# A change to a kernel

A Trainium2 kernel in raw Bass. Each change is traced through the code before it is run; then its result is given, and at the end why.

## The inputs

From the reference program:

~~~python
kernel_name = 'mk_conv_preact_d1_conv_nchw512_a931c7'
_drawn_inputs = setup_inputs
def setup_inputs(seed: int = 0):
    np.random.seed(seed)
    _w = jnp.asarray
    def _rec_inputs():
        import jax
        import jax.numpy as jnp
        _gk = jax.random.key(seed)
        x = -7.109e-05 + 0.9999 * jax.random.normal(jax.random.fold_in(_gk, 1), (8, 512, 128, 128), jnp.float32)
        return x
    x = _rec_inputs()
    def _L0_conv_setup():
        import jax, jax.numpy as jnp
        import numpy as np
        GROUPS = 32
        C = 512
        CG = C // GROUPS
        B, H, W = (8, 128, 128)
        EPS = 1e-05
        def _gn(x, w, b):
            m = jnp.mean(x, axis=(2, 3), keepdims=True)
            v = jnp.mean((x - m) ** 2, axis=(2, 3), keepdims=True)
            xn = (x - m) * jax.lax.rsqrt(v + EPS)
            return xn * w[None, :, None, None] + b[None, :, None, None]
        def _conv1x1(x, w, b):
            return jnp.einsum('nchw,oc->nohw', x, w) + b[None, :, None, None]
        key = jax.random.key(seed)
        ks = jax.random.split(key, 12)
        s = lambda k, shape: jax.random.normal(k, shape, dtype=jnp.float32) * 0.05
        return {'x': jax.random.normal(ks[0], (B, C, H, W), dtype=jnp.float32), 'w_cc': s(ks[1], (CG, 2 * CG)), 'b_cc': s(ks[2], (CG,)), 'gn1_w': jnp.ones((CG,), jnp.float32), 'gn1_b': jnp.zeros((CG,), jnp.float32), 'w_s1': s(ks[3], (CG, CG)), 'b_s1': s(ks[4], (CG,)), 'w_ph': s(ks[5], (CG, CG)), 'b_ph': s(ks[6], (CG,)), 'w_pw': s(ks[7], (CG, CG)), 'b_pw': s(ks[8], (CG,)), 'w_s3': s(ks[9], (CG, CG, 3, 3)), 'b_s3': s(ks[10], (CG,)), 'gn2_w': jnp.ones((CG,), jnp.float32), 'gn2_b': jnp.zeros((CG,), jnp.float32)}
    _L0_conv_all = _L0_conv_setup()
    _L0_conv_in = {k: v for k, v in _L0_conv_all.items() if k in ('w_cc', 'b_cc', 'gn1_w', 'gn1_b', 'w_s1', 'b_s1', 'w_ph', 'b_ph', 'w_pw', 'b_pw', 'w_s3', 'b_s3', 'gn2_w', 'gn2_b', )}
    del _L0_conv_all
    return {
        "x": x,
        "L0_conv_w_cc": _L0_conv_in["w_cc"],
        "L0_conv_b_cc": _L0_conv_in["b_cc"],
        "L0_conv_gn1_w": _L0_conv_in["gn1_w"],
        "L0_conv_gn1_b": _L0_conv_in["gn1_b"],
        "L0_conv_w_s1": _L0_conv_in["w_s1"],
        "L0_conv_b_s1": _L0_conv_in["b_s1"],
        "L0_conv_w_ph": _L0_conv_in["w_ph"],
        "L0_conv_b_ph": _L0_conv_in["b_ph"],
        "L0_conv_w_pw": _L0_conv_in["w_pw"],
        "L0_conv_b_pw": _L0_conv_in["b_pw"],
        "L0_conv_w_s3": _L0_conv_in["w_s3"],
        "L0_conv_b_s3": _L0_conv_in["b_s3"],
        "L0_conv_gn2_w": _L0_conv_in["gn2_w"],
        "L0_conv_gn2_b": _L0_conv_in["gn2_b"],
    }
def setup_inputs(seed=0):
    import zlib
    import numpy as np
    out = dict(_drawn_inputs(seed))
    spreads = {'L0_conv_gn1_w': (1.0, 0.2),
     'L0_conv_gn1_b': (0.0, 0.8),
     'L0_conv_gn2_w': (1.0, 0.6),
     'L0_conv_gn2_b': (0.0, 0.8)}
    factors = {'L0_conv_w_s1': 22.983,
     'L0_conv_b_s1': 8.0,
     'L0_conv_w_ph': 8.0,
     'L0_conv_b_ph': 8.0,
     'L0_conv_w_pw': 8.0,
     'L0_conv_b_pw': 8.0,
     'L0_conv_b_s3': 64.0}
    for name, (base, spread) in spreads.items():
        noise = np.random.default_rng([zlib.crc32(name.encode()), seed]).standard_normal(out[name].shape)
        drawn = base * np.exp(spread * noise) if base else spread * noise
        out[name] = jnp.asarray(drawn.astype(out[name].dtype))
    for name, factor in factors.items():
        out[name] = (out[name] * factor).astype(out[name].dtype)
    return out
~~~

## The kernel

This version passes the check below. Parts that the changes do not touch are left out, as marked.

~~~python
from contextlib import ExitStack
import concourse.bass as bass
from concourse import mybir
F32 = mybir.dt.float32
BF16 = mybir.dt.bfloat16
ALU = mybir.AluOpType
ACT = mybir.ActivationFunctionType
AX_X = mybir.AxisListType.X
P = 128
N, C, HT, W = 8, 512, 128, 128
CG = 16
RB = P // CG
NB = HT // RB
GROUPS = N * C // CG
PIX = HT * W
WP = W + 2
UNITS = GROUPS // 2
XS = 4
EPS = 1e-5
KW = 3
HALO = 2 * CG * KW
HALF = 2
BB = 4
RUN = (NB - 2) * WP + W
W_LOADS = 6
PER = 4
def conv_attention(nc, x, by_channel, wconv, same_channel, row_masks, halo_mask, out):
    x_g = x.rearrange("n (g c) (b r) w -> (n g) r c b w", c=CG, r=RB)
    out_g = out.rearrange("n (g c) (b r) w -> (n g) r c b w", c=CG, r=RB)
    with ExitStack() as ctx:
        def sb(name, shape, dt=F32):
            return ctx.enter_context(nc.sbuf_tensor(name, shape, dt))
        def psum(name, shape):
            return ctx.enter_context(nc.psum_tensor(name, shape, F32))
        def sem(name):
            return ctx.enter_context(nc.semaphore(name))
        xt = sb("xt", [P, XS, 2, NB, W])
        gated = sb("gated", [P, 2, 2, NB, WP])
        halo = sb("halo", [HALO, 2, 2, NB * WP])
        sp_buf = sb("sp_buf", [P, 4, NB, W])
        junk = sb("junk", [P, 3, NB * W], BF16)
        weights = sb("weights", [P, by_channel.shape[1]])
        whalo_in = sb("whalo_in", [HALO, CG])
        masks = sb("masks", [P, 3, RB])
        hmask = sb("hmask", [HALO, RB])
        mask_pix = sb("mask_pix", [P, RB])
        W_conv = sb("W_conv", [P, KW, P])
        w_part = sb("w_part", [P, 2, KW, P])
        W_halo = sb("W_halo", [HALO, P])
        W_s1h = sb("W_s1h", [P, P])
        W_s1w = sb("W_s1w", [P, P])
        W_rows = sb("W_rows", [P, P])
# ... lines 53 to 59 left out
        M_chan = sb("M_chan", [P, P])
        S_chan = sb("S_chan", [P, P])
        sums = sb("sums", [P, 2, 2, NB])
# ... lines 63 to 73 left out
        negm = sb("negm", [P, 4, 2])
# ... lines 75 to 81 left out
        cgate = sb("cgate", [P, 2, 2])
        kfac = sb("kfac", [P, 4, 2])
        consts = sb("consts", [P, 8])
        ssum2 = sb("ssum2", [P, 4, 2])
        share2 = sb("share2", [P, 4, 2])
        negm2 = sb("negm2", [P, 4])
        ssq2 = sb("ssq2", [P, 4])
        var2_e = sb("var2_e", [P, 4])
        rstd2 = sb("rstd2", [P, 4])
        scale2 = sb("scale2", [P, 4])
        bias2 = sb("bias2", [P, 4])
        conv_ps = psum("conv_ps", [P, 2, HALF * BB, W])
        norm_ps = psum("norm_ps", [P, 512])
        pos_ps = psum("pos_ps", [P, 512])
        gn2_ps = psum("gn2_ps", [P, 512])
        cw_ps = psum("cw_ps", [P, 512])
        w_in = sem("w_in")
        w_dve = sem("w_dve")
        w_pe = sem("w_pe")
        w_pool = sem("w_pool")
        x_in = [[sem(f"x_in{s}{j}") for j in range(2)] for s in range(XS)]
        halo_in = [[sem(f"halo_in{s}{j}") for j in range(2)] for s in range(2)]
        stored = [sem(f"stored{s}") for s in range(4)]
        sums_done = sem("sums_done")
        tot_done = sem("tot_done")
# ... lines 107 to 120 left out
        mod_done = sem("mod_done")
        conv_mm = sem("conv_mm")
        evac = sem("evac")
        mean2_mm = sem("mean2_mm")
        maxima_mm = sem("maxima_mm")
        negm2_done = sem("negm2_done")
        sq2_done = sem("sq2_done")
# ... lines 128 to 138 left out
        cgn = sem("cgn")
        cgate_done = sem("cgate_done")
        kfac_done = sem("kfac_done")
        def later(n, first):
            return not isinstance(n, int) or n >= first
        def real(u):
            return not isinstance(u, int) or 0 <= u < UNITS
        def turns(eng, body):
            first, last = 1, (UNITS - 4) // PER
            for t in range(-3, first * PER):
                body(t, t % PER)
            with eng.Fori(first, last) as turn:
                for q in range(PER):
                    body(turn * PER + q, q)
            for t in range(last * PER, UNITS + 1):
                body(t, t % PER)
# ... lines 155 to 160 left out
        wconv_rep = wconv_rep.rearrange("p (kw kh o) -> p kw kh o", kw=KW, kh=3)
        V = {n: vec[:, i:i + 1] for i, n in enumerate(_VECS)}
        MAXIMA = slice(2, 2 + 2 * RB)
        VAR2 = slice(2, 3)
        block = ctx.enter_context(nc.Block())
        @block.sync
        def _(sp):
            sp.dma_start(weights[:].rearrange("p k -> p () k"), by_channel.rearrange("c k -> c () k").to_broadcast(
                [CG, RB, by_channel.shape[1]])).then_inc(w_in, 16)
            hv = wconv.rearrange("c (kw kh o) -> (c kw) kh o", kw=KW, kh=3)
            sp.dma_start(whalo_in[0:HALO // 2, :], hv[:, 0, :]).then_inc(w_in, 16)
            sp.dma_start(whalo_in[HALO // 2:HALO, :], hv[:, 2, :]).then_inc(w_in, 16)
            sp.dma_start(S_chan[:, :], same_channel).then_inc(w_in, 16)
            sp.dma_start(masks[:], row_masks).then_inc(w_in, 16)
            sp.dma_start(hmask[:, :], halo_mask).then_inc(w_in, 16)
            def body(t, q):
                u, s = t - 1, (q - 1) % XS
                v, vs = t + 3, (q + 3) % XS
                h, hs = t + 1, (q + 1) % 2
                def group(rows, n):
                    size = CG * PIX
                    at = n * size if isinstance(n, int) else sp.snap(n * size)
                    first = rows[0, 0]
                    return [bass.AP(tensor=first.tensor, offset=at + r * W, ap=[list(d) for d in first.ap])
                            for r in range(RB)]
                def load(j):
                    if real(v):
                        come = group(x_g, 2 * v + j)
                        if later(v, XS):
                            sp.wait_ge(final, 2 * (v - XS) + j + 1)
                        for r in range(RB):
                            sp.dma_start(xt[r:P:RB, vs, j], come[r]).then_inc(x_in[vs][j], 16)
                def store(j):
                    if real(u):
                        g = 2 * (s % 2) + j
                        to = group(out_g, 2 * u + j)
                        sp.wait_ge(final, 2 * u + j + 1)
                        for r in range(RB):
                            sp.dma_start(to[r], sp_buf[r:P:RB, g]).then_inc(stored[g], 16)
                def halo_rows(j):
                    if real(h):
                        flat = gated[:, hs, j].rearrange("p b w -> p (b w)")
                        sp.wait_ge(mod_done, 2 * h + j + 1)
                        for side in range(2):
                            row = RB - 1 if side == 0 else 0
                            src = flat[row:P:RB, 0:NB * WP]
                            at = 0 if side == 0 else WP
                            shifts = bass.AP(tensor=src.tensor, offset=src.offset + at,
                                             ap=[list(src.ap[0]), [1, KW], [1, RUN]])
                            to = WP if side == 0 else 0
                            sp.dma_start(halo[side * CG * KW:(side + 1) * CG * KW, hs, j, to:to + RUN],
                                         shifts).then_inc(halo_in[hs][j], 16)
                load(0)
                store(0)
                halo_rows(0)
                halo_rows(1)
                load(1)
                store(1)
            turns(sp, body)
            for g in range(4):
                sp.wait_ge(stored[g], 16 * RB * (GROUPS // 4))
        @block.gpsimd
        def _(pool):
            nc.gpsimd.memset(M_all[:, :], 1.0 / (CG * PIX)).then_inc(w_pool, 1)
            for i, value in enumerate((-0.5, 1.0 / (NB * W), 1.0, EPS)):
                nc.gpsimd.memset(consts[:, 2 * i:2 * i + 2], value).then_inc(w_pool, 1)
            nc.gpsimd.memset(halo[:], 0.0).then_inc(w_pool, 1)
            pool.wait_ge(w_pool, 6)
            pool.wait_ge(w_in, 16 * W_LOADS)
            def rstd2_power(u, s, j):
                g = 2 * (s % 2) + j
# ... lines 232 to 269 left out
            def gate_products(u, s, j):
                d = s % 2
                if j == 0:
                    pool.wait_ge(ghr_done, u + 1)
                    pool.wait_ge(gates_done, 4 * u + 4)
                    if later(u, 2):
                        pool.wait_ge(conv_mm, 4 * (u - 2) + 4)
                nc.gpsimd.tensor_tensor(gated[:, d, j, :, 1:1 + W],
                                        gate_w[:, d, j].unsqueeze(1).to_broadcast([P, NB, W]),
                                        gate_hr[:, d, j].unsqueeze(2).to_broadcast([P, NB, W]),
                                        ALU.mult).then_inc(gp_done, 1)
# ... lines 281 to 307 left out
        @block.scalar
        def _(act):
            act.wait_ge(w_in, 16 * W_LOADS)
            act.wait_ge(w_pool, 6)
            def evacuate(u, s, h):
                j, k = h // 2, h % 2
                g = 2 * (s % 2) + j
                act.wait_ge(conv_mm, 4 * u + h + 1)
                if k == 0:
                    if later(u, 2):
                        act.wait_ge(stored[g], 8 * RB * (u - s % 2))
                nc.scalar.activation(sp_buf[:, g, k * 8:k * 8 + 8], conv_ps[:, h % 2], ACT.Identity,
                                     bias=V["b_s3"], accum_out=ssum2[:, g, k:k + 1]).then_inc(evac, 1)
            def square2(u, s, j):
                g = 2 * (s % 2) + j
                n = 2 * u + j
                if j == 0:
                    act.wait_ge(mean2_mm, 2 * u + 1)
                else:
                    act.wait_ge(mean2_mm, 2 * u + 2)
                if later(n, 4):
                    act.wait_ge(sig2, n - 3)
                nc.scalar.activation(share2[:, g], gn2_ps[:, 0:2], ACT.Copy, scale=-1.0,
                                     accum_out=negm2[:, g:g + 1]).then_inc(negm2_done, 1)
                act.wait_ge(negm2_done, n + 1)
                act.wait_ge(evac, 2 * n + 2)
                if later(n, 1):
                    act.wait_ge(sq2_done, n)
                nc.scalar.activation(junk[:, 2], sp_buf[:, g].rearrange("p b w -> p (b w)"), ACT.Square,
                                     bias=negm2[:, g:g + 1], accum_out=ssq2[:, g:g + 1]).then_inc(sq2_done, 1)
            def variance2(u, s, j):
                g = 2 * (s % 2) + j
                n = 2 * u + j
                act.wait_ge(var2_mm, n + 1)
                if later(n, 4):
                    act.wait_ge(rstd2_done, n - 3)
                nc.scalar.activation(var2_e[:, g:g + 1], gn2_ps[:, VAR2], ACT.Identity,
                                     bias=consts[:, 6:7]).then_inc(var2_done, 1)
            def spatial_gate(u, s, j):
                g = 2 * (s % 2) + j
                n = 2 * u + j
                act.wait_ge(rstd2_done, n + 1)
                if later(n, 4):
                    act.wait_ge(sig2, n - 3)
                nc.scalar.activation(scale2[:, g:g + 1], rstd2[:, g:g + 1], ACT.Copy,
                                     scale=V["gn2_w"]).then_inc(aff2, 1)
                act.wait_ge(aff2, 2 * n + 1)
                nc.scalar.activation(bias2[:, g:g + 1], negm2[:, g:g + 1], ACT.Identity,
                                     scale=scale2[:, g:g + 1], bias=V["gn2_b"]).then_inc(aff2, 1)
                act.wait_ge(aff2, 2 * n + 2)
                act.wait_ge(sq2_done, n + 1)
                flat = sp_buf[:, g].rearrange("p b w -> p (b w)")
                nc.scalar.activation(flat, flat, ACT.Sigmoid, scale=scale2[:, g:g + 1],
                                     bias=bias2[:, g:g + 1]).then_inc(sig2, 1)
            def body(t, q):
                a, sa = t + 1, (q + 1) % XS
                da = sa % 2
                b, sb_ = t - 1, (q - 1) % XS
                if real(b):
                    evacuate(b, sb_, 3)
                if real(a):
                    act.wait_ge(mean_mm, a + 1)
                    if later(a, 4):
# ... lines 371 to 377 left out
                        nc.scalar.activation(junk[:, j], xt[:, sa, j].rearrange("p b w -> p (b w)"), ACT.Square,
                                             bias=negm[:, sa, j:j + 1],
                                             accum_out=ssq[:, da, j:j + 1]).then_inc(sq_done, 1)
                if real(b):
                    square2(b, sb_, 1)
                if real(t):
                    evacuate(t, q, 0)
                if real(a):
                    pos = pos_ps[:, 0:2 * (NB + W)].rearrange("p (j n) -> p j n", j=2)
                    act.wait_ge(pos_mm, a + 1)
# ... lines 388 to 393 left out
                    for j in range(2):
                        nc.scalar.activation(gate_w[:, da, j], pos[:, j, NB:NB + W], ACT.Sigmoid,
                                             scale=rstd[:, sa, j:j + 1], bias=b_pos[:, 1:2]).then_inc(gates_done, 1)
                if real(b):
                    variance2(b, sb_, 1)
                if real(t):
                    evacuate(t, q, 1)
                if real(b):
                    spatial_gate(b, sb_, 1)
                if real(t):
                    square2(t, q, 0)
                if real(t):
                    evacuate(t, q, 2)
                    variance2(t, q, 0)
                    spatial_gate(t, q, 0)
                if real(a):
                    act.wait_ge(cgn, 9 * a + 9)
                    if later(a, 2):
                        act.wait_ge(kfac_done, a - 1)
# ... lines 413 to 415 left out
        def _(dve):
            made = [0]
            def link(ins):
                made[0] += 1
                ins.then_inc(w_dve, 1)
                dve.wait_ge(w_dve, made[0])
            dve.wait_ge(w_in, 16 * W_LOADS)
            def expand(dst, rep, mask, parts=P):
                link(nc.vector.tensor_tensor(dst.rearrange("p (o r) -> p o r", r=RB),
                                             rep.unsqueeze(2).to_broadcast([parts, CG, RB]),
                                             mask.unsqueeze(1).to_broadcast([parts, CG, RB]), ALU.mult))
            for kw in range(KW):
                expand(W_conv[:, kw], wconv_rep[:, kw, 1], masks[:, 1])
                for i, kh in enumerate((0, 2)):
                    expand(w_part[:, i, kw], wconv_rep[:, kw, kh], masks[:, kh])
                    link(nc.vector.tensor_tensor(W_conv[:, kw], W_conv[:, kw], w_part[:, i, kw], ALU.add))
            expand(W_halo[:, :], whalo_in[:, :], hmask[:, :], HALO)
            expand(W_s1h[:, :], ws1_rep[:, :], masks[:, 1])
            expand(W_ph[:, :], wph_rep[:, :], masks[:, 1])
            expand(W_pw[:, :], wpw_rep[:, :], masks[:, 1])
            expand(W_gmp[:, :], wcc_rep[:, 1], masks[:, 1])
            for dst, rep in ((W_s1w, ws1_rep[:, :]), (W_gap, wcc_rep[:, 0])):
                link(nc.vector.tensor_scalar(dst[:, :].rearrange("p (o r) -> p o r", r=RB),
                                             rep.unsqueeze(2).to_broadcast([P, CG, RB]), 1.0 / RB, None, ALU.mult))
            link(nc.vector.tensor_scalar(M_chan[:, :], S_chan[:, :], 1.0 / PIX, None, ALU.mult))
            link(nc.vector.tensor_scalar(mask_pix[:, :], masks[:, 1], float(PIX), None, ALU.mult))
            dve.wait_ge(w_pe, 1)
            link(nc.vector.tensor_copy(W_rows_m[:, :], pos_ps[:, 0:P]))
            link(nc.vector.tensor_copy(W_cols_m[:, :], pos_ps[:, P:2 * P]))
            link(nc.vector.tensor_scalar(W_rows[:, :], pos_ps[:, 0:P], 1.0 / W, None, ALU.mult))
            link(nc.vector.tensor_scalar(W_cols[:, :], pos_ps[:, P:2 * P], 1.0 / NB, None, ALU.mult))
            link(nc.vector.tensor_tensor(b_pos[:, :], pos_ps[:, 2 * P:2 * P + 2], vec[:, 4:6], ALU.add))
            for s in range(2):
                for col in (0, WP - 1):
                    link(nc.vector.memset(gated[:, s, :, :, col:col + 1], 0.0))
            def finish(u, s, j):
                g = 2 * (s % 2) + j
                n = 2 * u + j
# ... lines 454 to 460 left out
            def body(t, q):
# ... lines 462 to 487 left out
                def modulate(j):
                    if real(a):
                        dve.wait_ge(gp_done, 2 * a + j + 1)
                        nc.vector.scalar_tensor_tensor(gated[:, da, j, :, 1:1 + W], xt[:, sa, j],
                                                       negm[:, sa, j:j + 1], gated[:, da, j, :, 1:1 + W],
                                                       ALU.add, ALU.mult).then_inc(mod_done, 1)
                row_sums(0)
                if real(a):
# ... lines 496 to 540 left out
            turns(dve, body)
        @block.tensor
        def _(pe):
            pe.wait_ge(w_dve, 24)
            nc.tensor.matmul(pos_ps[:, 0:P], W_s1h[:, :], W_ph[:, :], start=True, stop=True)
            nc.tensor.matmul(pos_ps[:, P:2 * P], W_s1w[:, :], W_pw[:, :], start=True, stop=True)
            nc.tensor.matmul(pos_ps[:, 2 * P:2 * P + 1], W_ph[:, :], V["b_s1"], start=True, stop=True)
            nc.tensor.matmul(pos_ps[:, 2 * P + 1:2 * P + 2], W_pw[:, :], V["b_s1"], start=True,
                             stop=True).then_inc(w_pe, 1)
            pe.wait_ge(w_dve, 29)
            pe.wait_ge(w_pool, 6)
            pos = pos_ps[:, 0:2 * (NB + W)].rearrange("p (j n) -> p j n", j=2)
            def mm(ps, lhsT, rhs, start=True, stop=True):
                return nc.tensor.matmul(ps, lhsT, rhs, start=start, stop=stop)
            def body(t, q):
# ... lines 556 to 558 left out
                def mean():
                    if real(a):
                        pe.wait_ge(tot_done, a + 1)
                        if later(a, 1):
                            pe.wait_ge(var_done, a)
                        mm(norm_ps[:, 0:2], M_all[:, :], tot[:, da]).then_inc(mean_mm, 1)
                def maxima():
                    if real(a):
                        pe.wait_ge(mxx_done, a + 1)
                        if later(a, 1):
                            pe.wait_ge(ch_done, a)
                        mm(cw_ps[:, MAXIMA], M_chan[:, :], maxima_in[:, da]).then_inc(maxima_mm, 1)
                def mean2(u, s, j):
                    if real(u):
                        n = 2 * u + j
                        pe.wait_ge(evac, 2 * n + 2)
                        if later(n, 1):
                            pe.wait_ge(var2_done, n)
                        mm(gn2_ps[:, 0:2], M_chan[:, :], ssum2[:, 2 * (s % 2) + j]).then_inc(mean2_mm, 1)
                def var2(u, s, j):
                    if real(u):
                        g = 2 * (s % 2) + j
                        n = 2 * u + j
                        pe.wait_ge(sq2_done, n + 1)
                        pe.wait_ge(negm2_done, n + 1)
                        mm(gn2_ps[:, VAR2], M_chan[:, :], ssq2[:, g:g + 1]).then_inc(var2_mm, 1)
                def variance():
                    if real(a):
                        pe.wait_ge(sq_done, 2 * a + 2)
                        pe.wait_ge(negm_done, a + 1)
                        mm(norm_ps[:, 2:4], M_all[:, :], ssq[:, da]).then_inc(var_mm, 1)
                def positions():
                    if real(a):
                        pe.wait_ge(sums_done, 2 * a + 2)
                        pe.wait_ge(fold4_done, 2 * a + 2)
                        pe.wait_ge(negm_done, a + 1)
                        if later(a, 1):
                            pe.wait_ge(gates_done, 4 * a)
                        shift = negm[:, sa].unsqueeze(2)
                        mm(pos[:, :, 0:NB], W_rows[:, :], sums[:, da], stop=False)
                        mm(pos[:, :, 0:NB], W_rows_m[:, :], shift.to_broadcast([P, 2, NB]), start=False)
                        for i in range(4):
                            mm(pos[:, :, NB:NB + W], W_cols[:, :], fold4[:, da, :, i], start=i == 0, stop=False)
                        mm(pos[:, :, NB:NB + W], W_cols_m[:, :], shift.to_broadcast([P, 2, W]),
                           start=False).then_inc(pos_mm, 1)
                def channel():
                    if real(a):
                        pe.wait_ge(cin, 3 * a + 3)
                        pe.wait_ge(gmx_done, a + 1)
                        mm(cw_ps[:, 0:2], W_gap[:, :], gap_n[:, da], stop=False)
                        mm(cw_ps[:, 0:2], W_gmp[:, :], gmx_n[:, da], start=False).then_inc(ch_mm, 1)
                def conv(h, first, last):
                    if not real(t):
                        return
                    j, k = h // 2, h % 2
                    d = q % 2
                    if first == 0:
                        pe.wait_ge(mod_done, 2 * t + j + 1)
                        if later(4 * t + h, 2):
                            pe.wait_ge(evac, 4 * t + h - 1)
                    for i in range(first, last):
                        w, bank = i // 2, i % 2
                        band = (2 * k + bank) * BB
                        o = conv_ps[:, h % 2, bank * BB:(bank + 1) * BB]
                        if w < KW:
                            mm(o, W_conv[:, w], gated[:, d, j, band:band + BB, w:w + W],
                               start=w == 0, stop=False)
                        else:
                            if bank == 0:
                                pe.wait_ge(halo_in[d][j], 16 * (t - d) + 32)
                            rows = halo[:, d, j].rearrange("p (b w) -> p b w", w=WP)
                            ins = mm(o, W_halo[:, :], rows[:, band:band + BB, 0:W], start=False)
                    if last == 8:
                        ins.then_inc(conv_mm, 1)
                mean()
                conv(0, 0, 2)
                maxima()
                conv(0, 2, 4)
                mean2(b, sb_, 1)
                conv(0, 4, 7)
                variance()
                conv(0, 7, 8)
                positions()
                conv(1, 0, 1)
                var2(b, sb_, 1)
                conv(1, 1, 7)
                channel()
                conv(1, 7, 8)
                conv(2, 0, 3)
                mean2(t, q, 0)
                conv(2, 3, 8)
                conv(3, 0, 4)
                var2(t, q, 0)
                conv(3, 4, 8)
            turns(pe, body)
_VECS = ["b_cc", "gn1_w", "gn1_b", "b_s1", "b_ph", "b_pw", "b_s3", "gn2_w", "gn2_b"]
def kernel(**inputs):
    import numpy as np
    import concourse.bacc as bacc
    from concourse.bass_utils import run_bass_kernel_spmd
    def get(name):
        return np.asarray(inputs["L0_conv_" + name])
    r = np.arange(P) % RB
    o = np.arange(RB)
    same_channel = (np.arange(P)[:, None] // RB == np.arange(P)[None, :] // RB).astype(np.float32)
    row_masks = np.stack([o[None, :] == (r[:, None] + 1 - kh) for kh in range(3)], 1).astype(np.float32)
    halo_mask = np.zeros((HALO, RB), np.float32)
    halo_mask[:HALO // 2, 0] = 1
    halo_mask[HALO // 2:, RB - 1] = 1
    wconv = get("w_s3").transpose(1, 3, 2, 0).reshape(CG, KW * 3 * CG)
    arrays = {
        "x": np.asarray(inputs["x"]),
        "by_channel": np.concatenate([get("w_cc").reshape(CG, 2, CG).transpose(2, 1, 0).reshape(CG, 2 * CG),
                                      wconv, get("w_s1"), get("w_ph").T, get("w_pw").T,
                                      np.stack([get(n) for n in _VECS], 1)], 1),
        "wconv": wconv,
        "same_channel": same_channel,
        "row_masks": row_masks.reshape(P, 3 * RB),
        "halo_mask": halo_mask,
    }
    arrays = {f"in_{n}": np.ascontiguousarray(a) for n, a in arrays.items()}
    nc = bacc.Bacc("TRN2", target_bir_lowering=False, num_devices=1)
    t = {n[3:]: nc.dram_tensor(n, a.shape, mybir.dt.from_np(a.dtype), kind="ExternalInput").ap()
         for n, a in arrays.items()}
    out = nc.dram_tensor("out_0", (N, C, HT, W), F32, kind="ExternalOutput").ap()
    conv_attention(nc, t["x"], t["by_channel"], t["wconv"],
                   t["same_channel"], t["row_masks"], t["halo_mask"], out)
    res = run_bass_kernel_spmd(nc, [arrays], core_ids=[0])
    return res.results[0]["out_0"]
~~~

## The check

Each version is built for the chip and then run in the instruction-level simulator with its race detector on. The run must end, and the outputs must be finite and agree with the reference within bounds. A version can fail by a data race, a semaphore race, a deadlock, NaN or inf, wrong values, a read of memory that it has not written, or a refusal by the build. The simulator fills memory that was never written with NaN and refuses most reads of bytes that still belong to an earlier tile.

## Change 1, to the kernel above

~~~diff
--- before.py
+++ after.py
@@ -18,13 +18,14 @@
 XS = 4
 EPS = 1e-5
 KW = 3
-HALO = 2 * CG * KW
-HALF = 2
 BB = 4
-RUN = (NB - 2) * WP + W
-W_LOADS = 6
+BANKS = NB // BB
+PAIRS = RB // 2
+QUAD = 2 * CG
+ROW_TILE = P // 2
+W_LOADS = 3
 PER = 4
-def conv_attention(nc, x, by_channel, wconv, same_channel, row_masks, halo_mask, out):
+def conv_attention(nc, x, by_channel, same_channel, row_masks, out):
     x_g = x.rearrange("n (g c) (b r) w -> (n g) r c b w", c=CG, r=RB)
     out_g = out.rearrange("n (g c) (b r) w -> (n g) r c b w", c=CG, r=RB)
     with ExitStack() as ctx:
@@ -35,18 +36,14 @@
         def sem(name):
             return ctx.enter_context(nc.semaphore(name))
         xt = sb("xt", [P, XS, 2, NB, W])
-        gated = sb("gated", [P, 2, 2, NB, WP])
-        halo = sb("halo", [HALO, 2, 2, NB * WP])
+        gated = sb("gated", [P, 2, 2, NB + 2, WP])
         sp_buf = sb("sp_buf", [P, 4, NB, W])
         junk = sb("junk", [P, 3, NB * W], BF16)
         weights = sb("weights", [P, by_channel.shape[1]])
-        whalo_in = sb("whalo_in", [HALO, CG])
         masks = sb("masks", [P, 3, RB])
-        hmask = sb("hmask", [HALO, RB])
         mask_pix = sb("mask_pix", [P, RB])
         W_conv = sb("W_conv", [P, KW, P])
         w_part = sb("w_part", [P, 2, KW, P])
-        W_halo = sb("W_halo", [HALO, P])
         W_s1h = sb("W_s1h", [P, P])
         W_s1w = sb("W_s1w", [P, P])
         W_rows = sb("W_rows", [P, P])
@@ -82,15 +79,15 @@
         cgate = sb("cgate", [P, 2, 2])
         kfac = sb("kfac", [P, 4, 2])
         consts = sb("consts", [P, 8])
-        ssum2 = sb("ssum2", [P, 4, 2])
-        share2 = sb("share2", [P, 4, 2])
+        ssum2 = sb("ssum2", [P, 4, BANKS])
+        share2 = sb("share2", [P, 4, BANKS])
         negm2 = sb("negm2", [P, 4])
         ssq2 = sb("ssq2", [P, 4])
         var2_e = sb("var2_e", [P, 4])
         rstd2 = sb("rstd2", [P, 4])
         scale2 = sb("scale2", [P, 4])
         bias2 = sb("bias2", [P, 4])
-        conv_ps = psum("conv_ps", [P, 2, HALF * BB, W])
+        conv_ps = psum("conv_ps", [P, BANKS, BB, W])
         norm_ps = psum("norm_ps", [P, 512])
         pos_ps = psum("pos_ps", [P, 512])
         gn2_ps = psum("gn2_ps", [P, 512])
@@ -100,7 +97,6 @@
         w_pe = sem("w_pe")
         w_pool = sem("w_pool")
         x_in = [[sem(f"x_in{s}{j}") for j in range(2)] for s in range(XS)]
-        halo_in = [[sem(f"halo_in{s}{j}") for j in range(2)] for s in range(2)]
         stored = [sem(f"stored{s}") for s in range(4)]
         sums_done = sem("sums_done")
         tot_done = sem("tot_done")
@@ -139,6 +135,9 @@
         cgn = sem("cgn")
         cgate_done = sem("cgate_done")
         kfac_done = sem("kfac_done")
+        def row_partitions(r):
+            at = QUAD * (r // 2) + r % 2
+            return slice(at, QUAD * (r // 2 + 1), 2)
         def later(n, first):
             return not isinstance(n, int) or n >= first
         def real(u):
@@ -161,22 +160,16 @@
         wconv_rep = wconv_rep.rearrange("p (kw kh o) -> p kw kh o", kw=KW, kh=3)
         V = {n: vec[:, i:i + 1] for i, n in enumerate(_VECS)}
         MAXIMA = slice(2, 2 + 2 * RB)
-        VAR2 = slice(2, 3)
+        VAR2 = slice(BANKS, BANKS + 1)
         block = ctx.enter_context(nc.Block())
         @block.sync
         def _(sp):
-            sp.dma_start(weights[:].rearrange("p k -> p () k"), by_channel.rearrange("c k -> c () k").to_broadcast(
-                [CG, RB, by_channel.shape[1]])).then_inc(w_in, 16)
-            hv = wconv.rearrange("c (kw kh o) -> (c kw) kh o", kw=KW, kh=3)
-            sp.dma_start(whalo_in[0:HALO // 2, :], hv[:, 0, :]).then_inc(w_in, 16)
-            sp.dma_start(whalo_in[HALO // 2:HALO, :], hv[:, 2, :]).then_inc(w_in, 16)
+            sp.dma_start(weights[:, :], by_channel).then_inc(w_in, 16)
             sp.dma_start(S_chan[:, :], same_channel).then_inc(w_in, 16)
             sp.dma_start(masks[:], row_masks).then_inc(w_in, 16)
-            sp.dma_start(hmask[:, :], halo_mask).then_inc(w_in, 16)
             def body(t, q):
                 u, s = t - 1, (q - 1) % XS
                 v, vs = t + 3, (q + 3) % XS
-                h, hs = t + 1, (q + 1) % 2
                 def group(rows, n):
                     size = CG * PIX
                     at = n * size if isinstance(n, int) else sp.snap(n * size)
@@ -189,31 +182,16 @@
                         if later(v, XS):
                             sp.wait_ge(final, 2 * (v - XS) + j + 1)
                         for r in range(RB):
-                            sp.dma_start(xt[r:P:RB, vs, j], come[r]).then_inc(x_in[vs][j], 16)
+                            sp.dma_start(xt[row_partitions(r), vs, j], come[r]).then_inc(x_in[vs][j], 16)
                 def store(j):
                     if real(u):
                         g = 2 * (s % 2) + j
                         to = group(out_g, 2 * u + j)
                         sp.wait_ge(final, 2 * u + j + 1)
                         for r in range(RB):
-                            sp.dma_start(to[r], sp_buf[r:P:RB, g]).then_inc(stored[g], 16)
-                def halo_rows(j):
-                    if real(h):
-                        flat = gated[:, hs, j].rearrange("p b w -> p (b w)")
-                        sp.wait_ge(mod_done, 2 * h + j + 1)
-                        for side in range(2):
-                            row = RB - 1 if side == 0 else 0
-                            src = flat[row:P:RB, 0:NB * WP]
-                            at = 0 if side == 0 else WP
-                            shifts = bass.AP(tensor=src.tensor, offset=src.offset + at,
-                                             ap=[list(src.ap[0]), [1, KW], [1, RUN]])
-                            to = WP if side == 0 else 0
-                            sp.dma_start(halo[side * CG * KW:(side + 1) * CG * KW, hs, j, to:to + RUN],
-                                         shifts).then_inc(halo_in[hs][j], 16)
+                            sp.dma_start(to[r], sp_buf[row_partitions(r), g]).then_inc(stored[g], 16)
                 load(0)
                 store(0)
-                halo_rows(0)
-                halo_rows(1)
                 load(1)
                 store(1)
             turns(sp, body)
@@ -224,8 +202,7 @@
             nc.gpsimd.memset(M_all[:, :], 1.0 / (CG * PIX)).then_inc(w_pool, 1)
             for i, value in enumerate((-0.5, 1.0 / (NB * W), 1.0, EPS)):
                 nc.gpsimd.memset(consts[:, 2 * i:2 * i + 2], value).then_inc(w_pool, 1)
-            nc.gpsimd.memset(halo[:], 0.0).then_inc(w_pool, 1)
-            pool.wait_ge(w_pool, 6)
+            pool.wait_ge(w_pool, 5)
             pool.wait_ge(w_in, 16 * W_LOADS)
             def rstd2_power(u, s, j):
                 g = 2 * (s % 2) + j
@@ -273,8 +250,8 @@
                     pool.wait_ge(ghr_done, u + 1)
                     pool.wait_ge(gates_done, 4 * u + 4)
                     if later(u, 2):
-                        pool.wait_ge(conv_mm, 4 * (u - 2) + 4)
-                nc.gpsimd.tensor_tensor(gated[:, d, j, :, 1:1 + W],
+                        pool.wait_ge(conv_mm, 8 * (u - 2) + 8)
+                nc.gpsimd.tensor_tensor(gated[:, d, j, 1:1 + NB, 1:1 + W],
                                         gate_w[:, d, j].unsqueeze(1).to_broadcast([P, NB, W]),
                                         gate_hr[:, d, j].unsqueeze(2).to_broadcast([P, NB, W]),
                                         ALU.mult).then_inc(gp_done, 1)
@@ -308,15 +285,15 @@
         @block.scalar
         def _(act):
             act.wait_ge(w_in, 16 * W_LOADS)
-            act.wait_ge(w_pool, 6)
-            def evacuate(u, s, h):
-                j, k = h // 2, h % 2
+            act.wait_ge(w_pool, 5)
+            def evacuate(u, s, n):
+                j, k = n // BANKS, n % BANKS
                 g = 2 * (s % 2) + j
-                act.wait_ge(conv_mm, 4 * u + h + 1)
+                act.wait_ge(conv_mm, 8 * u + n + 1)
                 if k == 0:
                     if later(u, 2):
                         act.wait_ge(stored[g], 8 * RB * (u - s % 2))
-                nc.scalar.activation(sp_buf[:, g, k * 8:k * 8 + 8], conv_ps[:, h % 2], ACT.Identity,
+                nc.scalar.activation(sp_buf[:, g, k * BB:(k + 1) * BB], conv_ps[:, k], ACT.Identity,
                                      bias=V["b_s3"], accum_out=ssum2[:, g, k:k + 1]).then_inc(evac, 1)
             def square2(u, s, j):
                 g = 2 * (s % 2) + j
@@ -327,10 +304,10 @@
                     act.wait_ge(mean2_mm, 2 * u + 2)
                 if later(n, 4):
                     act.wait_ge(sig2, n - 3)
-                nc.scalar.activation(share2[:, g], gn2_ps[:, 0:2], ACT.Copy, scale=-1.0,
+                nc.scalar.activation(share2[:, g], gn2_ps[:, 0:BANKS], ACT.Copy, scale=-1.0,
                                      accum_out=negm2[:, g:g + 1]).then_inc(negm2_done, 1)
                 act.wait_ge(negm2_done, n + 1)
-                act.wait_ge(evac, 2 * n + 2)
+                act.wait_ge(evac, BANKS * (n + 1))
                 if later(n, 1):
                     act.wait_ge(sq2_done, n)
                 nc.scalar.activation(junk[:, 2], sp_buf[:, g].rearrange("p b w -> p (b w)"), ACT.Square,
@@ -364,7 +341,7 @@
                 da = sa % 2
                 b, sb_ = t - 1, (q - 1) % XS
                 if real(b):
-                    evacuate(b, sb_, 3)
+                    evacuate(b, sb_, 7)
                 if real(a):
                     act.wait_ge(mean_mm, a + 1)
                     if later(a, 4):
@@ -378,10 +355,11 @@
                         nc.scalar.activation(junk[:, j], xt[:, sa, j].rearrange("p b w -> p (b w)"), ACT.Square,
                                              bias=negm[:, sa, j:j + 1],
                                              accum_out=ssq[:, da, j:j + 1]).then_inc(sq_done, 1)
+                if real(t):
+                    evacuate(t, q, 0)
+                    evacuate(t, q, 1)
                 if real(b):
                     square2(b, sb_, 1)
-                if real(t):
-                    evacuate(t, q, 0)
                 if real(a):
                     pos = pos_ps[:, 0:2 * (NB + W)].rearrange("p (j n) -> p j n", j=2)
                     act.wait_ge(pos_mm, a + 1)
@@ -394,18 +372,21 @@
                     for j in range(2):
                         nc.scalar.activation(gate_w[:, da, j], pos[:, j, NB:NB + W], ACT.Sigmoid,
                                              scale=rstd[:, sa, j:j + 1], bias=b_pos[:, 1:2]).then_inc(gates_done, 1)
+                if real(t):
+                    evacuate(t, q, 2)
                 if real(b):
                     variance2(b, sb_, 1)
                 if real(t):
-                    evacuate(t, q, 1)
+                    evacuate(t, q, 3)
                 if real(b):
                     spatial_gate(b, sb_, 1)
                 if real(t):
+                    evacuate(t, q, 4)
                     square2(t, q, 0)
-                if real(t):
-                    evacuate(t, q, 2)
+                    evacuate(t, q, 5)
                     variance2(t, q, 0)
                     spatial_gate(t, q, 0)
+                    evacuate(t, q, 6)
                 if real(a):
                     act.wait_ge(cgn, 9 * a + 9)
                     if later(a, 2):
@@ -420,23 +401,27 @@
                 ins.then_inc(w_dve, 1)
                 dve.wait_ge(w_dve, made[0])
             dve.wait_ge(w_in, 16 * W_LOADS)
-            def expand(dst, rep, mask, parts=P):
-                link(nc.vector.tensor_tensor(dst.rearrange("p (o r) -> p o r", r=RB),
-                                             rep.unsqueeze(2).to_broadcast([parts, CG, RB]),
-                                             mask.unsqueeze(1).to_broadcast([parts, CG, RB]), ALU.mult))
+            def expand(dst, rep, mask):
+                by_row = mask.rearrange("p (q t) -> p q t", t=2)
+                for pair in range(PAIRS):
+                    link(nc.vector.tensor_tensor(
+                        dst[:, QUAD * pair:QUAD * (pair + 1)].rearrange("p (o t) -> p o t", t=2),
+                        rep.unsqueeze(2).to_broadcast([P, CG, 2]),
+                        by_row[:, pair].unsqueeze(1).to_broadcast([P, CG, 2]), ALU.mult))
             for kw in range(KW):
                 expand(W_conv[:, kw], wconv_rep[:, kw, 1], masks[:, 1])
                 for i, kh in enumerate((0, 2)):
                     expand(w_part[:, i, kw], wconv_rep[:, kw, kh], masks[:, kh])
                     link(nc.vector.tensor_tensor(W_conv[:, kw], W_conv[:, kw], w_part[:, i, kw], ALU.add))
-            expand(W_halo[:, :], whalo_in[:, :], hmask[:, :], HALO)
             expand(W_s1h[:, :], ws1_rep[:, :], masks[:, 1])
             expand(W_ph[:, :], wph_rep[:, :], masks[:, 1])
             expand(W_pw[:, :], wpw_rep[:, :], masks[:, 1])
             expand(W_gmp[:, :], wcc_rep[:, 1], masks[:, 1])
             for dst, rep in ((W_s1w, ws1_rep[:, :]), (W_gap, wcc_rep[:, 0])):
-                link(nc.vector.tensor_scalar(dst[:, :].rearrange("p (o r) -> p o r", r=RB),
-                                             rep.unsqueeze(2).to_broadcast([P, CG, RB]), 1.0 / RB, None, ALU.mult))
+                for pair in range(PAIRS):
+                    link(nc.vector.tensor_scalar(
+                        dst[:, QUAD * pair:QUAD * (pair + 1)].rearrange("p (o t) -> p o t", t=2),
+                        rep.unsqueeze(2).to_broadcast([P, CG, 2]), 1.0 / RB, None, ALU.mult))
             link(nc.vector.tensor_scalar(M_chan[:, :], S_chan[:, :], 1.0 / PIX, None, ALU.mult))
             link(nc.vector.tensor_scalar(mask_pix[:, :], masks[:, 1], float(PIX), None, ALU.mult))
             dve.wait_ge(w_pe, 1)
@@ -445,9 +430,7 @@
             link(nc.vector.tensor_scalar(W_rows[:, :], pos_ps[:, 0:P], 1.0 / W, None, ALU.mult))
             link(nc.vector.tensor_scalar(W_cols[:, :], pos_ps[:, P:2 * P], 1.0 / NB, None, ALU.mult))
             link(nc.vector.tensor_tensor(b_pos[:, :], pos_ps[:, 2 * P:2 * P + 2], vec[:, 4:6], ALU.add))
-            for s in range(2):
-                for col in (0, WP - 1):
-                    link(nc.vector.memset(gated[:, s, :, :, col:col + 1], 0.0))
+            link(nc.vector.memset(gated[:].rearrange("p s j b w -> p (s j b w)"), 0.0))
             def finish(u, s, j):
                 g = 2 * (s % 2) + j
                 n = 2 * u + j
@@ -488,8 +471,8 @@
                 def modulate(j):
                     if real(a):
                         dve.wait_ge(gp_done, 2 * a + j + 1)
-                        nc.vector.scalar_tensor_tensor(gated[:, da, j, :, 1:1 + W], xt[:, sa, j],
-                                                       negm[:, sa, j:j + 1], gated[:, da, j, :, 1:1 + W],
+                        nc.vector.scalar_tensor_tensor(gated[:, da, j, 1:1 + NB, 1:1 + W], xt[:, sa, j],
+                                                       negm[:, sa, j:j + 1], gated[:, da, j, 1:1 + NB, 1:1 + W],
                                                        ALU.add, ALU.mult).then_inc(mod_done, 1)
                 row_sums(0)
                 if real(a):
@@ -541,14 +524,14 @@
             turns(dve, body)
         @block.tensor
         def _(pe):
-            pe.wait_ge(w_dve, 24)
+            pe.wait_ge(w_dve, 68)
             nc.tensor.matmul(pos_ps[:, 0:P], W_s1h[:, :], W_ph[:, :], start=True, stop=True)
             nc.tensor.matmul(pos_ps[:, P:2 * P], W_s1w[:, :], W_pw[:, :], start=True, stop=True)
             nc.tensor.matmul(pos_ps[:, 2 * P:2 * P + 1], W_ph[:, :], V["b_s1"], start=True, stop=True)
             nc.tensor.matmul(pos_ps[:, 2 * P + 1:2 * P + 2], W_pw[:, :], V["b_s1"], start=True,
                              stop=True).then_inc(w_pe, 1)
-            pe.wait_ge(w_dve, 29)
-            pe.wait_ge(w_pool, 6)
+            pe.wait_ge(w_dve, 74)
+            pe.wait_ge(w_pool, 5)
             pos = pos_ps[:, 0:2 * (NB + W)].rearrange("p (j n) -> p j n", j=2)
             def mm(ps, lhsT, rhs, start=True, stop=True):
                 return nc.tensor.matmul(ps, lhsT, rhs, start=start, stop=stop)
@@ -571,10 +554,10 @@
                 def mean2(u, s, j):
                     if real(u):
                         n = 2 * u + j
-                        pe.wait_ge(evac, 2 * n + 2)
+                        pe.wait_ge(evac, BANKS * (n + 1))
                         if later(n, 1):
                             pe.wait_ge(var2_done, n)
-                        mm(gn2_ps[:, 0:2], M_chan[:, :], ssum2[:, 2 * (s % 2) + j]).then_inc(mean2_mm, 1)
+                        mm(gn2_ps[:, 0:BANKS], M_chan[:, :], ssum2[:, 2 * (s % 2) + j]).then_inc(mean2_mm, 1)
                 def var2(u, s, j):
                     if real(u):
                         g = 2 * (s % 2) + j
@@ -607,49 +590,55 @@
                         pe.wait_ge(gmx_done, a + 1)
                         mm(cw_ps[:, 0:2], W_gap[:, :], gap_n[:, da], stop=False)
                         mm(cw_ps[:, 0:2], W_gmp[:, :], gmx_n[:, da], start=False).then_inc(ch_mm, 1)
-                def conv(h, first, last):
-                    if not real(t):
-                        return
-                    j, k = h // 2, h % 2
-                    d = q % 2
-                    if first == 0:
-                        pe.wait_ge(mod_done, 2 * t + j + 1)
-                        if later(4 * t + h, 2):
-                            pe.wait_ge(evac, 4 * t + h - 1)
-                    for i in range(first, last):
-                        w, bank = i // 2, i % 2
-                        band = (2 * k + bank) * BB
-                        o = conv_ps[:, h % 2, bank * BB:(bank + 1) * BB]
-                        if w < KW:
-                            mm(o, W_conv[:, w], gated[:, d, j, band:band + BB, w:w + W],
-                               start=w == 0, stop=False)
-                        else:
-                            if bank == 0:
-                                pe.wait_ge(halo_in[d][j], 16 * (t - d) + 32)
-                            rows = halo[:, d, j].rearrange("p (b w) -> p b w", w=WP)
-                            ins = mm(o, W_halo[:, :], rows[:, band:band + BB, 0:W], start=False)
-                    if last == 8:
+                def tiles(u, d, n, half, kw, start):
+                    j, k = n // BANKS, n % BANKS
+                    for o in range(PAIRS):
+                        band = 1 + BB * k
+                        if half == 1 and o == 0:
+                            band -= 1
+                        if half == 0 and o == PAIRS - 1:
+                            band += 1
+                        rows = slice(ROW_TILE * half, ROW_TILE * (half + 1))
+                        cols = slice(QUAD * o, QUAD * (o + 1))
+                        ins = mm(conv_ps[cols, k], W_conv[rows, kw, cols],
+                                 gated[rows, d, j, band:band + BB, kw:kw + W], start=start and kw == 0,
+                                 stop=not start and kw == KW - 1)
+                    return ins
+                def slot(n, first=0, last=KW):
+                    if real(t) and first == 0:
+                        if n % BANKS == 0:
+                            pe.wait_ge(mod_done, 2 * t + n // BANKS + 1)
+                        if later(8 * t + n, BANKS):
+                            pe.wait_ge(evac, 8 * t + n - BANKS + 1)
+                        pe.wait_ge(w_dve, 74)
+                    for kw in range(first, last):
+                        if real(t):
+                            tiles(t, q % 2, n, 0, kw, True)
+                        if n > 0:
+                            if real(t):
+                                ins = tiles(t, q % 2, n - 1, 1, kw, False)
+                        elif real(b):
+                            ins = tiles(b, sb_ % 2, 7, 1, kw, False)
+                    if last == KW and (real(t) if n > 0 else real(b)):
                         ins.then_inc(conv_mm, 1)
                 mean()
-                conv(0, 0, 2)
                 maxima()
-                conv(0, 2, 4)
+                slot(0)
+                slot(1)
                 mean2(b, sb_, 1)
-                conv(0, 4, 7)
+                positions()
+                slot(2)
+                slot(3, 0, 1)
                 variance()
-                conv(0, 7, 8)
-                positions()
-                conv(1, 0, 1)
+                channel()
+                slot(3, 1, KW)
+                slot(4)
                 var2(b, sb_, 1)
-                conv(1, 1, 7)
-                channel()
-                conv(1, 7, 8)
-                conv(2, 0, 3)
+                slot(5)
                 mean2(t, q, 0)
-                conv(2, 3, 8)
-                conv(3, 0, 4)
+                slot(6)
+                slot(7)
                 var2(t, q, 0)
-                conv(3, 4, 8)
             turns(pe, body)
 _VECS = ["b_cc", "gn1_w", "gn1_b", "b_s1", "b_ph", "b_pw", "b_s3", "gn2_w", "gn2_b"]
 def kernel(**inputs):
@@ -658,30 +647,25 @@
     from concourse.bass_utils import run_bass_kernel_spmd
     def get(name):
         return np.asarray(inputs["L0_conv_" + name])
-    r = np.arange(P) % RB
+    p = np.arange(P)
+    c, r = p % QUAD // 2, 2 * (p // QUAD) + p % 2
     o = np.arange(RB)
-    same_channel = (np.arange(P)[:, None] // RB == np.arange(P)[None, :] // RB).astype(np.float32)
-    row_masks = np.stack([o[None, :] == (r[:, None] + 1 - kh) for kh in range(3)], 1).astype(np.float32)
-    halo_mask = np.zeros((HALO, RB), np.float32)
-    halo_mask[:HALO // 2, 0] = 1
-    halo_mask[HALO // 2:, RB - 1] = 1
+    same_channel = (c[:, None] == c[None, :]).astype(np.float32)
+    row_masks = np.stack([o[None, :] == (r[:, None] + 1 - kh) % RB for kh in range(3)], 1).astype(np.float32)
     wconv = get("w_s3").transpose(1, 3, 2, 0).reshape(CG, KW * 3 * CG)
     arrays = {
         "x": np.asarray(inputs["x"]),
         "by_channel": np.concatenate([get("w_cc").reshape(CG, 2, CG).transpose(2, 1, 0).reshape(CG, 2 * CG),
                                       wconv, get("w_s1"), get("w_ph").T, get("w_pw").T,
-                                      np.stack([get(n) for n in _VECS], 1)], 1),
-        "wconv": wconv,
+                                      np.stack([get(n) for n in _VECS], 1)], 1)[c],
         "same_channel": same_channel,
         "row_masks": row_masks.reshape(P, 3 * RB),
-        "halo_mask": halo_mask,
     }
     arrays = {f"in_{n}": np.ascontiguousarray(a) for n, a in arrays.items()}
     nc = bacc.Bacc("TRN2", target_bir_lowering=False, num_devices=1)
     t = {n[3:]: nc.dram_tensor(n, a.shape, mybir.dt.from_np(a.dtype), kind="ExternalInput").ap()
          for n, a in arrays.items()}
     out = nc.dram_tensor("out_0", (N, C, HT, W), F32, kind="ExternalOutput").ap()
-    conv_attention(nc, t["x"], t["by_channel"], t["wconv"],
-                   t["same_channel"], t["row_masks"], t["halo_mask"], out)
+    conv_attention(nc, t["x"], t["by_channel"], t["same_channel"], t["row_masks"], out)
     res = run_bass_kernel_spmd(nc, [arrays], core_ids=[0])
     return res.results[0]["out_0"]
~~~

### Trace

1. Hunks in order.
 - Constants: HALO, HALF and RUN go; BANKS=4, PAIRS=4, QUAD=32, ROW_TILE=64, W_LOADS=3.
 - Buffers: `gated` gains two rows per image; `halo`, `whalo_in`, `hmask` and `W_halo` go; `ssum2`/`share2` widen to 4; `conv_ps` becomes [P,4,4,128]; the `halo_in` semaphores go.
 - `row_partitions(r)` is new; `VAR2` is column 4.
 - Sync: three constant loads, new partition slices, no halo DMAs.
 - Pool: no halo memset, `w_pool` 5, `conv_mm` eight per unit.
 - ACT: `evacuate` per bank, reordered.
 - DVE: `expand` per row pair, one memset of `gated`, `modulate` on the interior.
 - PE: new `w_dve` counts, `tiles`/`slot`, reordered statistics.
 - Host: layout c, r; wrapped masks; `by_channel` indexed by c.

2. Layout. The host has `c, r = p % QUAD // 2, 2 * (p // QUAD) + p % 2`. `row_partitions(1)` is slice(1,32,2), giving 1,3..31, 16 partitions. `row_partitions(7)` is slice(97,128,2), also 16. Partition 97+2c has r=7 and channel c, so loads and stores match the host arrays. Each transfer still sees [16,16,128] on both sides, eight per load, so `x_in` and `stored` totals keep their values.

3. Weight columns. `expand` writes column 32*pair + 2*o + t, with mask column 2*pair + t. That is output channel o, row 2*pair+t, the same order as partitions. `same_channel` compares c. `M_chan` and the row-diagonal matrices therefore agree with the data. `mask_pix` takes `masks[:, 1]`, still one-hot at r.

4. Counts. Constant DMAs: weights, S_chan, masks give 48 = 16*3. Pool memsets: 1+4 = 5. DVE links: per kw, 4 + 2*(4+1) = 14; times three is 42. Four expands make 58, two times four scalings 66, M_chan 67, mask_pix 68: `pe.wait_ge(w_dve, 68)` fits. After `w_pe` five links give 73 and the memset 74. The DVE wait on `w_pe` comes after 68, so the start-up handshake does not cross.

5. Convolution values. Input row r with kh feeds output (r+1-kh)%8. r=7, kh=0 goes to output 0, which must read the previous block. It lies in half 1, output pair 0, where `band -= 1`. Other rows of half 1 (4..6) contribute nothing to pair 0. r=0, kh=2 goes to output 7 and must read the next block: half 0, pair 3, `band += 1`. Only that row of half 0 reaches pair 3. With k=0 the lowest row is 0, with k=3 the highest is 14..17; both pads exist in NB+2=18 rows. Columns run kw..kw+127 of 130. Values are right if the pads are zero.

6. Are the pads zero and the memset ordered before the interior? The memset flattens all 2*2*18*130 = 9360 elements and is link 74. PE waits 74 before the first `positions`, ACT's gates wait `pos_mm`, and Pool's `gate_products` waits `gates_done`. `modulate` waits `gp_done` and writes only 1..16 and 1..128. Later trips never touch the pads.

7. PSUM accumulation. `conv_ps` is four banks and the other four tensors one each: eight. One matmul writes 4*128 = 512 fp32, one bank, on 32 partitions. `start` is set only for half 0, kw 0, the first matmul of its bank and quadrant; the Trainium skill's PSUM page gives the clear as bank times written quadrants, so the four pairs do not clear each other. Half 0 kw 1, 2 and half 1 kw 0..2 add, and half 1 kw 2 closes with `stop`.

8. Do two row tiles collide in one bank? In slot n half 0 writes bank n%4 and half 1 writes bank (n-1)%4, so neighbours in issue lie in different banks. Half 1 reaches bank n only in slot n+1, after four half-1 matmuls on bank n-1 and four half-0 matmuls on bank n+1. The TensorE page states that matmuls start and end in program order, and those eight occupy both row groups over all column groups. At t=128 slot 0 only four half-1 matmuls and `var2` lie between, each a later finisher than the half-0 write. Tile starts are 0/64 and 0/32/64/96, which that page lists.

9. `conv_mm`. Slot n>0 of t signals image n-1, slot 0 signals (t-1, 7). After slot n of t the count is 8t+n. `evacuate(u,n)` waits 8u+n+1: for n=7 this is slot 0 of u+1. First trip t=0: slot 0 signals nothing, slot 1 gives 1. Last, t=128: slot 0 gives 1024 = 8*127+8, and `sb_%2` is 1 for unit 127. `gate_products` waits all eight images of u-2, so both halves have finished reading `gated`.

10. Bank reuse. Slot n waits evac 8t+n-3, which covers image 8t+n-4. ACT issues 7 of b, then 0..6 of t, so the count follows image order. Slot 4 waits 8t+1, slot 7 waits 8t+4.

11. Does the reordered ACT lock with PE? For a middle trip: slot 0, then evac 7 of b; `mean2(b,1)` needs evac 8t, already given. `positions` needs `gates_done` 4a, from the earlier body. Slot 2 releases evac 1, then `square2(b,1)`, then `pos_mm` is ready. Slot 3 releases evac 2; slot 4 then `var2(b,1)` releases `variance2(b,1)`. Evac 3 follows, giving 8t+4 for `mean2(t,0)`. Evac 4 needs slot 5, issued before that. `square2(t,0)` has its mean; evac 5 needs slot 6. Slot 7 waits 8t+4, then `var2(t,0)` needs `sq2_done`, already passed. Evac 6 needs slot 7. No cycle in these.

12. A new edge: (b,7) completes only after `mean()` and `maxima()` of body t, so `evacuate(b,7)` now follows `mxx_done` and `tot_done` of unit a. If DVE reached `mxx_done` only after a value that ACT makes later in that body, the engines would lock. The lines producing it are left out; what is printed (`maxima` formerly sat almost at the head of the body) shows no such dependence.

13. `gn2_ps`: `mean2` writes columns 0..3, `square2` reads them with accumulation over four, `var2` writes column 4 after `negm2_done`. The next `mean2` waits `var2_done`. `ssum2` of unit u is rewritten two units later, after PE has read it.

14. SBUF: `gated` grows 4160 B, `halo` frees 33280 B. Removed halo waits guarded only `halo` and the halo DMAs; `mod_done` is still waited for in slots 0 and 4.

15. Weighing. Sums, masks, thresholds and bank ownership all close. The riskiest access is half 1 accumulating into a bank that half 0 just left, closed by `tiles(t, q % 2, n - 1, 1, kw, False)` trailing by one slot. Residual doubt lies in row-tile treatment and the unseen producer of `mxx_done`. The forecast is a pass.

Verdict before the run: it passes the check (chance of passing: 79 in 100).

### Result

The version failed with a data race.

~~~text
PsumBankConflict: PSUM bank conflict (core 0): PE WRITE(conv_ps) and the earlier PE WRITE(conv_ps) both use PSUM bank 0, partitions 0-31, and nothing orders them: the earlier instruction is PE instruction #27 and engine PE is only synchronized with PE instructions through #16. PSUM collision: two Tensor Engine matmuls from different row tiles (stationary operands at SBUF partitions 0 and 64, tiling mode 64x32) write the same PSUM bank quadrant (partitions 0-31 and 0-31) without ordering. The PE array runs different row tiles of one tiling mode concurrently; on trn2 this is NRT error 1004 (PSUM_COLLISION) at 4 or more fp32 columns per matmul and silently wrong sums at 1-2 columns.
Prior Instruction I-3843 :  PE Matmult out=[dt.float32@conv_ps_set:[[2048, 32], [1, 512]]] in=[dt.float32@gated_set+132:[[9360, 64], [130, 4], [1, 128]], dt.float32@W_conv_set+256:[[384, 64], [1, 32]]] start_tensor_calc=False stop_tensor_calc=False tile_size=(64, 32) tile_position=(0, 0) 
Current Instruction I-3852 :  PE Matmult out=[dt.float32@conv_ps_set:[[2048, 32], [1, 512]]] in=[dt.float32@gated_set+599040:[[9360, 64], [130, 4], [1, 128]], dt.float32@W_conv_set+24576:[[384, 64], [1, 32]]] start_tensor_calc=False stop_tensor_calc=False tile_size=(64, 32) tile_position=(64, 0) 
~~~

## Trying a fix

The message sets two TensorE writes to bank 0, partitions 0-31, side by side. I-3843 reads `gated` at +132 and `W_conv` at +256: half 0, kw 2, pair 0 of image 0, in slot 0. I-3852 reads +599040 = 64*9360 and +24576 = 64*384: half 1, kw 0, same pair and image, in slot 1. The change's `tiles(t, q % 2, n - 1, 1, kw, False)` only trails by one slot. Step 8 took issue order for ordering, but row tiles 0 and 64 run concurrently. Half 1 must wait for half 0's completion, in every slot, the seam `tiles(b, sb_ % 2, 7, 1, kw, False)` included. Half 0's last matmul can count it; before slot n's half 1, 8t+n are due. The reverse handover already has `conv_mm` and `evac`.

~~~diff
--- before.py
+++ after.py
@@ -117,4 +117,5 @@
         mod_done = sem("mod_done")
         conv_mm = sem("conv_mm")
+        half_mm = sem("half_mm")
         evac = sem("evac")
         mean2_mm = sem("mean2_mm")
@@ -614,5 +615,9 @@
                     for kw in range(first, last):
                         if real(t):
-                            tiles(t, q % 2, n, 0, kw, True)
+                            upper = tiles(t, q % 2, n, 0, kw, True)
+                            if kw == KW - 1:
+                                upper.then_inc(half_mm, 1)
+                        if kw == 0 and (real(t) if n > 0 else real(b)):
+                            pe.wait_ge(half_mm, 8 * t + n)
                         if n > 0:
                             if real(t):
~~~

Each slot's half 0 adds one after kw 2; the next slot waits for it before half 1, and its own increment comes after that wait. At t=0 slot 0 no wait is made; at t=128 the wait is 1024, all 128*8 increments. The awaited matmuls precede the wait in the same queue, so it adds no cycle. One semaphore replaces four removed. What remains is a hidden fault, mainly `channel()` now standing before `var2(b, sb_, 1)` with its producers left out. Chance of passing: 82 in 100.

The patched version passed the check.

The run confirms that the wait on `half_mm` orders the two row tiles, and that no second fault shows in the check; the patched version was not run on a chip. It is a real completion order and keeps the split into halves. Half 1's first pair waits for all four pairs of the previous slot's half 0, of which it needs only its own. The feared lock of `channel()` before `var2(b, sb_, 1)` did not appear.

## Why change 1 failed

Two row tiles may not write one bank and quadrant at the same time, and software must synchronize them. The rule is the chip's, from the Trainium skill's PSUM page, which measured error 1004 at 4 or more columns; here there are 512. Before the change both convolution operands started at partition 0, one row tile, so queue order was enough. Whether this spacing collides on a chip is not run.

The trace in hindsight. Step 8 asked the right question and closed it wrongly. It counted intervening matmuls as if distance were an ordering, while the TensorE page says that different row tiles run concurrently.

Looking in `slot` for a wait on a half-0 completion would have shown none: `mod_done`, `evac` and `w_dve` are waited for, and `evac` covers images up to 8t+n-4, not the preceding slot's half 0.

The step's count was also wrong at the start. It put four half-1 matmuls between the two writes, but at t=0 slot 0 `elif real(b)` is false, so after pair 0 of kw 2 three matmuls of slot 0 and four of slot 1 lie between. Step 15 repeated the reliance on distance: it said that bank ownership closes and took "trailing by one slot" as the ordering. The patched version puts the missing wait before half 1.

To carry over. When a change lets matmuls of different row tiles of one tiling mode write the same PSUM bank and quadrant, look for a semaphore wait (or an explicit TensorE drain) that follows the completion of the first row tile's matmul before the second writes. It may wait on that matmul directly, as `half_mm` does, or through another engine, as `conv_mm` and `evac` do for the reverse handover. Within one tiling mode, issue order, or matmuls in between, do not replace it.
